# A change to a kernel

A Trainium2 kernel in raw Bass. Each change is traced through the code before it is run; then its result is given, and at the end why.

## The inputs

From the reference program:

~~~python
kernel_name = 'mk_vit_tower_d2_tok_img768_r4_24424e'
~~~

The reference program's inputs, by name, type and shape:

~~~text
x: float32 [64, 3, 64, 64]
L0_tok_ln_gamma: float32 [3840]
L0_tok_ln_beta: float32 [3840]
L0_tok_w: float32 [3840, 192]
L0_tok_b: float32 [192]
L0_attn_w_qkv: float32 [192, 576]
L0_attn_b_qkv: float32 [576]
L0_attn_scale: float32 [12]
L0_attn_w_proj: float32 [192, 192]
L0_attn_b_proj: float32 [192]
L0_ffn_gumbel_weights: float32 [3]
L0_ffn_n1l_g: float32 [192]
L0_ffn_n1l_b: float32 [192]
L0_ffn_n1s_g: float32 [192]
L0_ffn_n1s_b: float32 [192]
L0_ffn_w_qkv: float32 [192, 576]
L0_ffn_w_proj: float32 [192, 192]
L0_ffn_b_proj: float32 [192]
L0_ffn_n2l_g: float32 [192]
L0_ffn_n2l_b: float32 [192]
L0_ffn_n2s_g: float32 [192]
L0_ffn_n2s_b: float32 [192]
L0_ffn_w_fc1: float32 [192, 768]
L0_ffn_b_fc1: float32 [768]
L0_ffn_w_fc2: float32 [768, 192]
L0_ffn_b_fc2: float32 [192]
L1_attn_W_attn: float32 [576, 192]
L1_attn_W_out: float32 [192, 192]
L1_attn_lambda_q1: float32 [8]
L1_attn_lambda_k1: float32 [8]
L1_attn_lambda_q2: float32 [8]
L1_attn_lambda_k2: float32 [8]
L1_ffn_Wg: float32 [192, 4]
L1_ffn_bg: float32 [4]
L1_ffn_We: float32 [4, 192, 8]
L1_ffn_be: float32 [4, 8]
L1_ffn_W1: float32 [4, 8, 192, 768]
L1_ffn_b1: float32 [4, 8, 768]
L1_ffn_W2: float32 [4, 8, 768, 192]
L1_ffn_b2: float32 [4, 8, 192]
~~~

## The kernel

This version passes the check below. Parts that the changes do not touch are left out, as marked.

~~~python
from contextlib import ExitStack
import numpy as np
import concourse.bass as bass
from concourse import mybir
from concourse.alu_op_type import AluOpType as ALU
ACT = mybir.ActivationFunctionType
F32 = mybir.dt.float32
U32 = mybir.dt.uint32
I32 = mybir.dt.int32
F16 = mybir.dt.float16
AX_X = mybir.AxisListType.X
P = 128
B, NCH, IMG, PATCH = 64, 3, 64, 16
SIDE = IMG // PATCH
NTOK = SIDE * SIDE
TOK = B * NTOK
T = TOK // P
TB = P // NTOK
D = 192
HC = D // 2
H, HH, HD = 12, 6, 16
QUAD = 32
QB = QUAD // NTOK
QH = QUAD // HD
HALF = TOK // 2
IB = B // 2
HID = 768
MC = HID // P
NSH = 5
NF = NCH * ((PATCH + 2) ** 2 - 4)
FC, FP = 8, P
SQ = 32
ONPE = 4
BETAS, SQUARES, SQUARES_AT = 4, (5, 7), 256
NPATCH = PATCH * PATCH * NSH * NCH
KEEP = (D, D // 2, D // 3)
G, E, KG, KE = 4, 8, 2, 4
NE = G * E
EPS_LN, EPS_GATE = 1e-5, 1e-6
LAMBDA_INIT = 0.8 - 0.6 * float(np.exp(-0.3 * 12))
KSEL = KG * KE
SLOTS = TOK
W2N = MC * D + MC
AHEAD = 4
STAGE = 2
REST = D - P
W1N = HID + MC // 2 * P
ROWN = D + NE
MAXT = KSEL * T + NE
GROUPS = ((0, 4), (4, 8))
WEIGH = 4
FIRST = 16
CELL = E * E + E
PACK, PACKED = 3, (NE + 1) // 3
NEG = -1.0e30
def tower_order():
    return [
        ("tok", "T", 0), ("pixels", "T", (0, 6)), ("ln", "A", 0), ("put", "A", 0), ("xT", "A", 0), ("pixels", "T", (6, 8)), ("qk", "A", (0, 0)),
        ("tok", "T", 1), ("ln", "A", 1), ("qk", "A", (0, 1)), ("front", "A", (0, 0)), ("put", "A", 1), ("front", "A", (0, 1)), ("xT", "A", 1),
        ("back", "A", (0, 0)), ("qk", "A", (1, 0)), ("back", "A", (0, 1)), ("bias", "A", 0), ("V", "A", 0), ("av", "A", (0, 0)), ("V", "A", 1), ("gumbel", "B", 0), ("av", "A", (0, 1)),
        ("av", "A", (0, 2)), ("av", "A", (0, 3)), ("av", "A", (0, 4)), ("qk", "A", (1, 1)), ("av", "A", (0, 5)), ("ln", "z", 0),
        ("front", "A", (1, 0)), ("put", "z", 0), ("back", "A", (1, 0)), ("front", "A", (1, 1)), ("ln", "B", 0), ("back", "A", (1, 1)),
        ("put", "B", 0), ("av", "A", (1, 0)), ("xT", "B", 0), ("V", "B", 0), ("av", "A", (1, 1)), ("av", "A", (1, 2)), ("qk", "B", (0, 0)),
        ("qk", "B", (0, 1)), ("front", "B", (0, 0)), ("back", "B", (0, 0)), ("av", "A", (1, 3)), ("front", "B", (0, 1)), ("back", "B", (0, 1)),
        ("av", "A", (1, 4)), ("av", "B", (0, 0)), ("av", "A", (1, 5)), ("ln", "z", 1), ("av", "B", (0, 1)), ("put", "z", 1), ("ln", "B", 1),
        ("av", "B", (0, 2)), ("put", "B", 1), ("xT", "B", 1), ("av", "B", (0, 3)), ("av", "B", (0, 4)), ("qk", "B", (1, 0)), ("qk", "B", (1, 1)),
        ("front", "B", (1, 0)), ("av", "B", (0, 5)), ("ln", "M", 0), ("V", "B", 1), ("put", "M", 0), ("xT", "M", 0), ("back", "B", (1, 0)),
        ("lambda", "D", 0), ("front", "B", (1, 1)), ("back", "B", (1, 1)), ("fc1", "M", (0, 0, 3)), ("av", "B", (1, 0)), ("fc1", "M", (0, 1, 3)),
        ("av", "B", (1, 1)), ("fc2", "M", 0), ("fc2", "M", 1), ("ffn", "M", 0), ("ffn", "M", 1), ("fc2", "M", 2), ("ffn", "M", 2), ("fc2", "M", 3),
        ("av", "B", (1, 2)), ("ffn", "M", 3), ("av", "B", (1, 3)), ("ln", "D", 0), ("av", "B", (1, 4)), ("put", "D", 0), ("av", "B", (1, 5)),
        ("ln", "M", 1), ("put", "M", 1), ("xT", "D", 0), ("heads_in", "D", 0), ("xT", "M", 1), ("heads_in", "D", 1), ("fc1", "M", (1, 0, 2)),
        ("scores", "D", 0), ("probs", "D", 0), ("fc1", "M", (1, 0, 1)), ("heads_in", "D", 2), ("fc1", "M", (1, 0, 0)), ("scores", "D", 1),
        ("fc1", "M", (1, 1, 2)), ("heads_out", "D", 0), ("heads_proj", "D", 0), ("scores", "D", 2), ("heads_in", "D", 3), ("heads_add", "D", 0), ("fc1", "M", (1, 1, 1)),
        ("probs", "D", 1), ("probs", "D", 2), ("fc1", "M", (1, 1, 0)), ("scores", "D", 3),
        ("fc2", "M", 4), ("ffn", "M", 4), ("ln", "D", 1), ("heads_out", "D", 1), ("probs", "D", 3), ("put", "D", 1), ("xT", "D", 1), ("heads_proj", "D", 1),
        ("heads_in", "D", 4), ("heads_add", "D", 1), ("fc2", "M", 5), ("scores", "D", 4), ("ffn", "M", 5), ("ln", "D", 2), ("heads_out", "D", 2),
        ("probs", "D", 4), ("put", "D", 2), ("xT", "D", 2), ("heads_proj", "D", 2), ("heads_in", "D", 5), ("heads_add", "D", 2), ("fc2", "M", 6),
        ("scores", "D", 5), ("ffn", "M", 6), ("ln", "D", 3), ("heads_out", "D", 3), ("probs", "D", 5), ("put", "D", 3), ("xT", "D", 3),
        ("heads_proj", "D", 3), ("heads_in", "D", 6), ("heads_add", "D", 3), ("ln", "R", 0), ("fc2", "M", 7), ("scores", "D", 6), ("ffn", "M", 7),
        ("ln", "D", 4), ("heads_out", "D", 4), ("probs", "D", 6), ("put", "D", 4), ("xT", "D", 4), ("heads_proj", "D", 4),
        ("heads_in", "D", 7), ("heads_add", "D", 4), ("norm", "R", 0), ("scores", "D", 7), ("heads_out", "D", 5), ("heads_proj", "D", 5),
        ("heads_add", "D", 5), ("heads_out", "D", 6), ("heads_proj", "D", 6), ("probs", "D", 7), ("gates", "R", 0), ("heads_out", "D", 7),
        ("heads_proj", "D", 7), ("heads_add", "D", 6), ("heads_add", "D", 7), ("ln", "R", 1),
        ("cT", "R", 0), ("places", "R", 0), ("slots", "R", 0), ("norm", "R", 1), ("hot", "R", (0, 2)), ("gates", "R", 1), ("begin", "R", 0),
        ("rows", "R", (0, 2)), ("places", "R", 1), ("hot", "R", (2, 4)), ("rows", "R", (2, 4)), ("slots", "R", 1), ("counts", "R", 0),
        ("cT", "R", 1), ("rows", "R", (4, 8)), ("begin", "R", 1), ("table", "R", 0),
    ]
def pixel_layout():
    order = [(c, i, j) for c in range(NCH) for i in range(-1, PATCH + 1) for j in range(-1, PATCH + 1)
             if not (i in (-1, PATCH) and j in (-1, PATCH))]
    moves = [(0, 0), (0, -1), (0, 1), (-1, 0), (1, 0)]
    rows = np.full((NSH, FC * FP), -1, np.int64)
    for f, (c, i, j) in enumerate(order):
        for v, (di, dj) in enumerate(moves):
            pi, pj = i - di, j - dj
            if 0 <= pi < PATCH and 0 <= pj < PATCH:
                rows[v, f] = (pi * PATCH + pj) * NSH * NCH + v * NCH + c
    return order, rows
def attended(n, s):
    return tuple(4 * n + s - d if 0 <= s - d < 4 else None for d in range(3))
def group(L, n):
    return (n + 3, n + 4) if L == "D" and n else GROUPS[n]
def repeat(ap, axis, n):
    ap = ap.unsqueeze(axis)
    shape = list(ap.shape)
    shape[axis] = n
    return ap.broadcast_to(shape)
def vit_tower(nc, a, out):
    ctx = ExitStack()
    with ctx:
        def sb(name, shape, dtype=F32):
            return ctx.enter_context(nc.sbuf_tensor(name, shape, dtype))
        normed_rows = nc.dram_tensor("normed_rows", (TOK + P, ROWN), F32, kind="Internal").ap()
        sems = {}
        def sem(name):
            if name not in sems:
                sems[name] = ctx.enter_context(nc.semaphore(name))
            return sems[name]
        ident = sb("ident", [P, P])
        ones = sb("ones", [P, P])
        blockmask = sb("blockmask", [P, TB])
        headmask = sb("headmask", [HC, QH])
        selfmask = sb("selfmask", [HC, NTOK])
        tri = sb("tri", [P, E * E])
        fold = sb("fold", [FP, 2 * NSH * FC + FC])
        gamma5 = fold[:, 0:NSH * FC].rearrange("p (v c) -> p v c", v=NSH)
        beta5 = fold[:, NSH * FC:2 * NSH * FC].rearrange("p (v c) -> p v c", v=NSH)
        cnt = fold[:, 2 * NSH * FC:]
        cnt_wide = sb("cnt_wide", [FP, FC, SQ])
        square_rows = sb("square_rows", [P, TOK // 4])
        minus_half = sb("minus_half", [P, T])
        tokb = sb("tokb", [1, D])
        bias = {name: sb(f"bias_{name}", [P, D]) for name in ("A", "B", "M", "BS", "MS")}
        value_bias = sb("value_bias", [HC, 2, P])
        cols_sb = sb("cols_sb", [HC, 26])
        b1_sb = sb("b1_sb", [P, MC])
        gum = sb("gum", [P, 5])
        lamv = sb("lamv", [P, 4, 8])
        lam = sb("lam", [P, 8])
        headfac = sb("headfac", [P, 2, H])
        wab = sb("wab", [P, 2 * 2 * 3 * D])
        weights = {L: wab[0:HC, n * 6 * D:(n + 1) * 6 * D].rearrange("p (k n) -> p k n", k=2) for n, L in enumerate("AB")}
        weights["D"] = sb("wqkvD", [HC, 2, 3 * D])
        wout = {L: sb(f"wout{L}", [HC, 2, D]) for L in "ABS"}
        wout["D"] = sb("woutD", [P, 2, D])
        w1_space = sb("w1_space", [P, 2 * HID])
        w1 = w1_space[0:HC, :].rearrange("p (k m) -> p k m", k=2)
        w2_space = sb("w2_space", [P, W2N])
        w2 = w2_space[:, 0:MC * D].rearrange("p (m d) -> p m d", m=MC)
        w2small = sb("w2small", [P, MC * sum(KEEP)])
        w2s = [w2small[:, MC * sum(KEEP[:i]):MC * sum(KEEP[:i + 1])].rearrange("p (m n) -> p m n", m=MC) for i in range(3)]
        slot1 = sb("slot1", [P, NE])
        prefix = sb("prefix", [P, P])
        steps = sb("steps", [P, T - 1])
        slots_u = sb("slots_u", [P, T, KSEL], U32)
        picks = sb("picks", [P, T, KSEL])
        picks_rows = sb("picks_rows", [P, T, KSEL], F16)
        iota_wide = sb("iota_wide", [P, P, KSEL], F16)
        iota = sb("iota", [P, P])
        less_tok = sb("less_tok", [P, T])
        row_hot = sb("row_hot", [P, T, P, KSEL], F16)
        table_u = sb("table_u", [P, MAXT + 8], U32)
        starts = sb("starts", [P, NE + 2], I32)
        packed = sb("packed", [1, 2, PACKED], I32)
        landed = sb("landed", [1, P], I32)
        first_f = sb("first_f", [P, NE + 1])
        parity = sb("parity", [1, P], I32)
        number_u = sb("number_u", [P, 2], U32)
        fetch_u = sb("fetch_u", [P, 2], U32)
        wr = sb("wr", [HC, 2, G + NE])
        route = sb("route", [P, G + NE])
        b2all = sb("b2all", [NE, D])
        h = sb("h", [P, T, D])
        zx = sb("zx", [P, 2 * T * D])
        z = zx[:, 0:T * D].rearrange("p (t d) -> p t d", t=T)
        xn = zx[:, T * D:2 * T * D].rearrange("p (t d) -> p t d", t=T)
        tile_hot = zx[:].bitcast(F16).rearrange("p (s a) -> p s a", a=MAXT)
        v_space = sb("v_space", [P, T * D + FC])
        V = v_space[:, 0:T * D].rearrange("p (t d) -> p t d", t=T)
        xT = sb("xT", [HC, 2, TOK])
        oT = sb("oT", [HC, 2, 2, P])
        oT_heads = sb("oT_heads", [P, 2, 2, P])
        stats = sb("stats", [P, T, 6])
        mv = sb("mv", [P, T, 2])
        rstd = sb("rstd", [P, T])
        numbers = sb("numbers", [P, T + 1])
        tokst = sb("tokst", [P, T, 4])
        tmpt = sb("tmpt", [P, 2, D])
        colsum = sb("colsum", [P, D])
        cbias = sb("cbias", [P, D])
        smx = sb("smx", [HC, 2, IB])
        ssum = sb("ssum", [HC, 2, IB])
        srec = sb("srec", [HC, 2, IB])
        arena = sb("arena", [P, 24320])
        at = [0]
        def view(parts, n):
            v = arena[0:parts, at[0]:at[0] + n]
            at[0] += n
            return v
        w5 = view(FP, NSH * FC * D).rearrange("p (c v n) -> p c v n", c=FC, v=NSH)
        xf, xsq = [], []
        for n in range(2):
            xf.append(view(FP, FC * HALF).rearrange("p (c t) -> p c t", c=FC))
            xsq.append(view(FP, FC * HALF).rearrange("p (c t) -> p c t", c=FC))
        weff = v_space[0:FP, :].rearrange("p (c n) -> p c n", c=FC)
        foldsum = z[0:FP, 0, :]
        betasum = z[0:FP, 1, :]
        beta_rows = z[:, 2, :]
        beta_wide = zx[0:FP, T * D:T * D + ONPE * FC * SQ].rearrange("p (v c m) -> p v c m", v=ONPE, c=FC)
        at[0] = 0
        qD = view(P, T * D).rearrange("p (t n) -> p t n", t=T)
        prodS = [view(P, H * H * HD) for _ in range(2)]
        prodV = [view(P, H * H * HD) for _ in range(2)]
        scD = [view(P, 2 * H * H) for _ in range(3)]
        mxD = [view(P, 2 * H) for _ in range(3)]
        peff = [view(P, H * H) for _ in range(2)]
        behind_heads = at[0]
        qbd, prob, spread_v, qk = [], [], [], []
        for n in range(2):
            at[0] = n * behind_heads
            qbd += [view(HC, IB * QUAD).rearrange("p (b h i) -> p b h i", b=IB, h=QH) for _ in range(2)]
            prob.append(view(HC, 2 * HALF).rearrange("p (f x) -> p f x", f=2))
            spread_v.append(view(P, T // 2 * H * QUAD).rearrange("p (t h q x) -> p t h q x", t=T // 2, h=H // 2, q=2))
            qk.append(view(HC, 4 * HALF).rearrange("p (o x) -> p o x", o=4))
            if n == 0:
                hT_large = view(P, MC * HALF).rearrange("p (m t) -> p m t", m=MC)
                assert at[0] <= behind_heads
        ptbd = [view(P, H * P).rearrange("p (h b i) -> p h b i", h=H, b=TB) for _ in range(3)]
        behind_attention = at[0]
        at[0] = behind_heads
        hT = [view(P, MC * HALF).rearrange("p (m t) -> p m t", m=MC) for _ in range(3)] + [hT_large]
# ... lines 232 to 268 left out
        def gview(which, part):
            return gparts[which, part]
        bank = [ctx.enter_context(nc.psum_tensor(f"bank{i}", [P, 512], F32)) for i in range(8)]
# ... lines 272 to 275 left out
        def use(b, *key):
            uses[key] = (b, used[b])
            used[b] += 1
        def claim(*key):
            b, k = uses[key]
            if k:
                nc.tensor.wait_ge(free[b], k)
            return bank[b]
        def filled(eng, *key):
            b, k = uses[key]
            eng.wait_ge(full[b], k + 1)
            return bank[b]
        def was_read(eng, *key):
            b, k = uses[key]
            eng.wait_ge(free[b], k + 1)
        def full_of(*key):
            return full[uses[key][0]]
        def free_of(*key):
            return free[uses[key][0]]
        ORDER = tower_order()
        def plan(step, L, n):
            if step == "tok" and n == 0:
                for t in range(T):
                    use(t, "tok", t)
            elif step == "xT":
                for k in range(2):
                    use((k if n == 0 or L != "D" else 2 if n < 4 else 0), L, "xT", n, k)
            elif step == "qk":
                half, f = n
                for o in (f, 2 + f):
                    use(2 + o // 2, L, "qk", half, o)
            elif step == "V":
                for t in range(4 * n, 4 * n + 4):
                    use(t % 2, L, "V", t)
            elif step == "front":
                half, f = n
                use(2 + f, L, "score", half, f)
            elif step == "av":
                t, q, p = attended(*n)
                if t is not None:
# ... lines 316 to 320 left out
                if p is not None:
                    use(7, L, "proj", p)
            elif step == "bias":
                use(7, "bias")
            elif step == "fc1":
                half, part, i = n
# ... lines 327 to 330 left out
            elif step == "heads_in":
                use(4 + n % 2, L, "qk", n)
                use(6, L, "V", n)
            elif step == "heads_out":
# ... lines 335 to 358 left out
        def load(eng, lot, dst, src):
            lots[lot] = lots.get(lot, 0) + 16
            eng.dma_start(dst, src).then_inc(sem(f"in_{lot}"), 16)
        LOT = {"fold": 16, "const": 16 * 4, "late": 16 * 6, "A": 16 * 2, "B": 16 * 2, "D": 16 * 2, "mlp": 16 * 2, "small": 16 * 10, "tokb": 16,
               "route": 16 * 2}
        def loaded(eng, lot):
            eng.wait_ge(sem(f"in_{lot}"), LOT[lot])
        halves = "(k p) n -> p k n"
        def load_expert(eng, u, e):
            one = bass.ds(e, 1)
            eng.dma_start(mo_w1[u], a["moe_w1"][one].rearrange("o p n -> p (o n)")).then_inc(sem(f"in_expert{u}"), 16)
            eng.dma_start(mo_w2[u], a["moe_w2"][one].rearrange("o p n -> p (o n)")).then_inc(sem(f"in_expert{u}"), 16)
        def expert_start(eng, e, least):
            return eng.value_load(starts[0:1, bass.ds(e, 1)], min_val=least, max_val=MAXT)
        block = ctx.enter_context(nc.Block())
        @block.sync
        def _(sp):
# ... lines 376 to 392 left out
            for L in "ABM":
                load(sp, "small", bias[L][:], a[f"bias{L}"].broadcast_to([P, D]))
            load(sp, "small", b2all[:], a["moe_b2"])
            load(sp, "small", route[:], a["route"].broadcast_to([P, G + NE]))
# ... lines 397 to 421 left out
        COL = {"bqkA": 0, "n1l": 4, "n1s": 8, "n2l": 12, "n2s": 16, "scaleA": 20, "bvA": 22}
        @block.gpsimd
        def _(pool):
            step = [0]
            def link(ins):
                step[0] += 1
                ins.then_inc(sem("pool_step"), 1)
                pool.wait_ge(sem("pool_step"), step[0])
# ... lines 430 to 433 left out
            def widen_count():
                loaded(pool, "fold")
                nc.gpsimd.tensor_copy(cnt_wide[:], repeat(cnt, 2, SQ)).then_inc(sem("cnt_widened"), 1)
            def tok_rstd(n):
                s = slice(4 * n, 4 * n + 4)
                pool.wait_ge(sem("tokvar"), n + 1)
                nc.gpsimd.tensor_tensor(out=tokst[:, s, 3:4].rearrange("p t o -> p (t o)"), in0=tokst[:, s, 2:3].rearrange("p t o -> p (t o)"), in1=minus_half[:, s],
                                        op=ALU.pow).then_inc(sem("tokrstd"), 1)
            def gumbel():
                loaded(pool, "small")
                loaded(pool, "B")
# ... lines 445 to 447 left out
                def times(dst, src, g, p0, p1):
                    link(nc.gpsimd.tensor_scalar(out=dst, in0=src, scalar1=gum[p0:p1, g:g + 1], scalar2=None, op0=ALU.mult))
# ... lines 450 to 453 left out
                for L in "BM":
                    for c0, c1, g in ((0, KEEP[2], 4), (KEEP[2], KEEP[1], 3), (KEEP[1], D, 0)):
                        times(bias[L + "S"][:, c0:c1], bias[L][:, c0:c1], g, 0, P)
                for i in range(3):
                    nc.gpsimd.tensor_scalar(out=w2s[i][:], in0=w2[:, :, 0:KEEP[i]], scalar1=gum[:, i:i + 1], scalar2=None, op0=ALU.mult).then_inc(sem("small_weights"), 1)
            ln = [0]
            def ln_rstd(L, n):
                s = slice(*group(L, n))
                ln[0] += 1
                pool.wait_ge(sem("ln_stats"), ln[0])
                link(nc.gpsimd.tensor_scalar(out=rstd[:, s], in0=mv[:, s, 1:2].rearrange("p t o -> p (t o)"), scalar1=EPS_LN, scalar2=None, op0=ALU.add))
                nc.gpsimd.tensor_tensor(out=rstd[:, s], in0=rstd[:, s], in1=minus_half[:, s], op=ALU.pow).then_inc(sem("ln_rstd"), 1)
            def clear_values(n):
                for t in range(*GROUPS[n]):
                    filled(pool, "tok", t)
                nc.gpsimd.memset(spread_v[n], 0.0).then_inc(sem("values_clear"), 1)
            def add_bias(L, n):
                if n == 0:
                    loaded(pool, "small")
                if L == "A":
                    pool.wait_ge(sem("bias_made"), 1)
                by = bias[L + "S"] if L in "BM" and n else bias[L]
                res = h if L == "A" else z
                for t in range(4 * n, 4 * n + 4):
                    pool.wait_ge(sem(f"normed_{L}"), t + 1)
                    nc.gpsimd.tensor_tensor(out=res[:, t, :], in0=res[:, t, :], in1=by[:], op=ALU.add).then_inc(sem(f"biased_{L}"), 1)
            def weigh(t):
                pool.wait_ge(sem("D_probs"), t + 1)
                was_read(pool, "D", "V", t)
                if t >= 2:
                    pool.wait_ge(full_of("D", "oT", t - 2), uses["D", "oT", t - 2][1] + 1)
                p = peff[t % 2].rearrange("p (a b) -> p b a", a=H)
                v = V[:, t, :].rearrange("p (b x) -> p b x", x=HD)
                o = prodV[t % 2].rearrange("p (b a x) -> p b a x", a=H, x=HD)
                for b in range(0, H, H // WEIGH):
                    s = slice(b, b + H // WEIGH)
                    nc.gpsimd.tensor_tensor(out=o[:, s], in0=repeat(p[:, s], 3, HD), in1=repeat(v[:, s], 2, H), op=ALU.mult).then_inc(sem("D_weighed"), 1)
            def zero_rows():
                was_read(pool, "fc2", T - 1)
                nc.gpsimd.memset(cmpa[:, 0:4 * G * CELL], 0.0).then_inc(sem("compare_clear"), 1)
                nc.gpsimd.memset(padrow, 0.0).then_inc(sem("pad_ready"), 1)
            widen_count()
            for step_name, L, n in ORDER:
                if step_name == "tok":
                    tok_rstd(n)
                elif step_name == "xT" and L == "A":
                    clear_values(n)
                    if n == 1:
                        loaded(pool, "late")
                        nc.gpsimd.tensor_copy(iota_wide[:], repeat(iota[:], 2, KSEL)).then_inc(sem("iota_widened"), 1)
                elif step_name == "ln":
                    ln_rstd(L, n)
                    if L == "R" and n == 0:
                        zero_rows()
                elif step_name == "put" and L in "BM":
                    add_bias(L, n)
                elif step_name == "V" and L == "A":
                    add_bias(L, n)
                elif step_name == "gumbel":
                    gumbel()
                elif step_name == "probs":
                    weigh(n)
# ... lines 516 to 568 left out
        def _(act):
            def square(n, c0, c1):
                for c in range(c0, c1):
                    act.wait_ge(sem(f"in_later{c}" if n else f"in_pixels{c}"), 16)
                    nc.scalar.activation(xsq[n][:, c], xf[n][:, c], ACT.Square).then_inc(sem("squares"), 1)
            def store_squares(n):
                act.wait_ge(sem("square_sums"), n + 1)
                nc.scalar.activation(square_rows[:, n * P:(n + 1) * P], bank[SQUARES[n]][:, SQUARES_AT:SQUARES_AT + P], ACT.Copy).then_inc(sem("square_rows"), 1)
# ... lines 577 to 584 left out
            AFFINE = {"A": None, "B": (COL["n1l"], COL["n1s"]), "M": (COL["n2l"], COL["n2s"]), "D": None}
            def transposed(L, n):
                t0, t1 = group(L, n)
                for k in range(2):
# ... lines 589 to 595 left out
                    if AFFINE[L]:
                        c = AFFINE[L][n] + k
                        ins = nc.scalar.activation(dst, ps[0:HC, :], ACT.Identity, scale=cols_sb[:, c:c + 1], bias=cols_sb[:, c + 2:c + 3])
                    else:
                        ins = nc.scalar.activation(dst, ps[0:HC, :], ACT.Copy)
                    ins.then_inc(free_of(L, "xT", n, k), 1)
            def transposed_rows(t0, t1):
                for t in range(t0, t1):
                    ps = filled(act, "R", "xT", t)
                    nc.scalar.activation(xT[:, :, t * P:(t + 1) * P], ps[0:HC, 0:2 * P].rearrange("p (k x) -> p k x", k=2), ACT.Copy).then_inc(free_of("R", "xT", t), 1)
            def gate_exps(g):
                act.wait_ge(sem("gate_shifted"), 2 * g + 1)
                nc.scalar.activation(gview("E", "d"), gview("E", "d"), ACT.Exp).then_inc(sem("gate_exp"), 1)
                act.wait_ge(sem("gate_shifted"), 2 * g + 2)
                nc.scalar.activation(gview("G", "d"), gview("G", "d"), ACT.Exp).then_inc(sem("gate_exp"), 1)
            def number_rows(t0, t1):
                for t in range(t0, t1):
                    act.wait_ge(sem("row_hot"), t + 1)
                    hot = row_hot[:, t, :, :].rearrange("p x k -> p (x k)")
                    nc.scalar.activation(hot, hot, ACT.Copy, scale=less_tok[:, t:t + 1]).then_inc(sem("row_numbers"), 1)
            def chosen_columns(t0, t1):
                ps = filled(act, "cT", t0)
                nc.scalar.activation(cT[:, t0:t1, :].rearrange("p t x -> p (t x)"), ps[0:NE, 0:(t1 - t0) * P], ACT.Copy).then_inc(free_of("cT", t0), 1)
            def sums_begin(t0, t1):
                for t in range(t0, t1, 2):
                    ps = filled(act, "y0", t)
                    nc.scalar.activation(y[:, t:t + 2, :].rearrange("p t d -> p (t d)"), ps[:, 0:2 * D], ACT.Copy).then_inc(free_of("y0", t), 1)
            def store_qk(L, n, f):
                for o in (f, 2 + f):
                    ps = filled(act, L, "qk", n, o)
                    if L == "A":
                        ins = nc.scalar.activation(qk[n][:, o, :], ps[0:HC, :], ACT.Identity, bias=cols_sb[:, COL["bqkA"] + o:COL["bqkA"] + o + 1])
                    else:
                        ins = nc.scalar.activation(qk[n][:, o, :], ps[0:HC, :], ACT.Copy)
                    ins.then_inc(free_of(L, "qk", n, o), 1)
            def store_v(L, n):
                for t in range(4 * n, 4 * n + 4):
                    ps = filled(act, L, "V", t)
                    v = ps[:, 0:D].rearrange("p (h q x) -> p h q x", q=2, x=HD)
                    if L == "A" and t == 4 * n:
                        act.wait_ge(sem("values_clear"), n + 1)
                    nc.scalar.activation(spread_v[n][:, t - 4 * n, :, 0, 0:HD], v[:, :, 0, :], ACT.Copy)
                    nc.scalar.activation(spread_v[n][:, t - 4 * n, :, 1, HD:2 * HD], v[:, :, 1, :], ACT.Copy).then_inc(free_of(L, "V", t), 1)
            def exps(L, n, f):
                if L == "A":
                    act.wait_ge(sem("A_shifted"), 2 * n + f + 1)
                else:
                    was_read(act, L, "score", n, f)
                p = prob[n][:, f, :]
                nc.scalar.activation(p, p, ACT.Exp, scale={"A": 1.0, "B": HD ** -0.5}[L]).then_inc(sem(f"{L}_exp"), 1)
            def attend(L, n, s):
                _, q, _ = attended(n, s)
                if q is not None:
                    ps = filled(act, L, "oT", q)
                    k = turn[L, q]
                    if k >= 2:
                        act.wait_ge(full_of(*by_turn[k - 2][:1], "proj", by_turn[k - 2][1]), uses[by_turn[k - 2][0], "proj", by_turn[k - 2][1]][1] + 1)
                    nc.scalar.activation(oT[:, k % 2, :, :].rearrange("p k x -> p (k x)"), ps[0:HC, 0:2 * P], ACT.Copy).then_inc(free_of(L, "oT", q), 1)
            def widen_bias():
                c = COL["bvA"]
                for k in range(2):
                    nc.scalar.activation(value_bias[:, k, :], ones[0:HC, :], ACT.Copy, scale=cols_sb[:, c + k:c + k + 1]).then_inc(sem("bias_wide"), 1)
            def hidden(n, part, i):
                for m in range(3 * part, 3 * part + 3):
                    ps = filled(act, "fc1", i, m)
                    nc.scalar.activation(hT[i][:, m, :], ps[:, :], ACT.Gelu, bias=b1_sb[:, m:m + 1]).then_inc(free_of("fc1", i, m), 1)
            def store_qv(t):
                ps = filled(act, "D", "qk", t)
                nc.scalar.activation(qD[:, t, :], ps[:, 0:D], ACT.Copy).then_inc(sem("D_queries"), 1)
                ps = filled(act, "D", "V", t)
                nc.scalar.activation(V[:, t, :], ps[:, 0:D], ACT.Copy).then_inc(free_of("D", "V", t), 1)
            def head_exps(t):
                act.wait_ge(sem("D_shifted"), t + 1)
                nc.scalar.activation(scD[t % 3], scD[t % 3], ACT.Exp, scale=(HD // 2) ** -0.5).then_inc(sem("D_exp"), 1)
            def store_heads(q):
                ps = filled(act, "D", "oT", q)
                if q >= 2:
                    act.wait_ge(full_of("D", "proj", q - 2), uses["D", "proj", q - 2][1] + 1)
                nc.scalar.activation(oT_heads[:, q % 2, :, :].rearrange("p k x -> p (k x)"), ps[:, 0:2 * P], ACT.Copy).then_inc(free_of("D", "oT", q), 1)
            loaded(act, "small")
            act.wait_ge(sem("ones_set"), 2)
            for step_name, L, n in ORDER:
                if step_name == "tok" and n == 1:
                    store_squares(1)
                elif step_name == "xT":
                    transposed(L, n)
                elif step_name == "qk":
                    store_qk(L, *n)
                elif step_name == "V":
                    store_v(L, n)
                elif step_name == "bias":
                    widen_bias()
                elif step_name == "front":
                    exps(L, *n)
                elif step_name == "av":
                    attend(L, *n)
                elif step_name == "fc1":
# ... lines 693 to 712 left out
            def expert(e, first, end):
                u = e % AHEAD
                if e and e + AHEAD - 1 < NE:
                    act.wait_ge(full[0], first + moe_base[0])
                    load_expert(act, (u + AHEAD - 1) % AHEAD, e + AHEAD - 1)
                b1 = mo_w2[u][:, MC * D:W2N]
                act.wait_ge(sem(f"in_expert{u}"), 32 * (e // AHEAD + 1))
                with act.Fori(first, end) as i:
                    act.wait_ge(full[0], i + moe_base[0])
                    for m in range(MC):
                        act.wait_ge(full[2 + m], i + (moe_base[2 + m] + 1))
                        nc.scalar.activation(mo_hT[:, m, :], bank[2 + m][:, 0:P], ACT.Gelu, bias=b1[:, m:m + 1]).then_inc(free[2 + m], 1)
            act.wait_ge(sem("table_ready"), 1)
            first, end = expert_start(act, 0, 0), expert_start(act, 1, 1)
# ... lines 727 to 731 left out
        def _(dve):
            step = [0]
            def link(ins):
                step[0] += 1
                ins.then_inc(sem("dve_step"), 1)
                dve.wait_ge(sem("dve_step"), step[0])
# ... lines 738 to 740 left out
            def beta_part(c):
                if c:
                    dve.wait_ge(sem("beta_step"), c)
                    ins = stt(out=betasum, in0=w5[:, c, ONPE, :], scalar=beta5[:, ONPE, c:c + 1], in1=betasum, op0=ALU.mult, op1=ALU.add)
                else:
                    ins = ts(out=betasum, in0=w5[:, c, ONPE, :], scalar1=beta5[:, ONPE, c:c + 1], scalar2=None, op0=ALU.mult)
                ins.then_inc(sem("beta_step"), 1)
            def fold_part(c):
                dve.wait_ge(sem("weff"), c + 1)
                if c:
                    dve.wait_ge(sem("fold_step"), c)
                    ins = tt(out=foldsum, in0=foldsum, in1=weff[:, c, 0:D], op=ALU.add)
                else:
                    ins = nc.vector.tensor_copy(foldsum, weff[:, c, 0:D])
                ins.then_inc(sem("fold_step"), 1)
# ... lines 756 to 772 left out
            def tokenize(n):
                if n == 0:
                    filled(dve, "tok", 0)
                    filled(dve, "tok", 1)
                    nc.vector.tensor_copy(cbias[:], bank[0][:, 256:256 + D])
                    link(nc.vector.tensor_copy(colsum[:], bank[1][:, 256:256 + D]))
                s = slice(4 * n, 4 * n + 4)
                for t in range(4 * n, 4 * n + 4):
                    ps = filled(dve, "tok", t)
                    ins = nc.vector.tensor_copy(tokst[:, t, 0:2], ps[:, D:D + 2])
                link(ins)
# ... lines 784 to 788 left out
                for t in range(4 * n, 4 * n + 5):
                    if t < 4 * n + 4:
                        ps = bank[uses["tok", t][0]]
                        stt(out=tmpt[:, t % 2, :], in0=colsum[:], scalar=tokst[:, t, 0:1], in1=ps[:, 0:D], op0=ALU.mult, op1=ALU.subtract).then_inc(free_of("tok", t), 1)
                    if t > 4 * n:
                        q = t - 1
                        was_read(dve, "tok", q)
                        link(stt(out=h[:, q, :], in0=tmpt[:, q % 2, :], scalar=tokst[:, q, 3:4], in1=cbias[:], op0=ALU.mult, op1=ALU.add))
            ln = {}
            def ln_stats(L, n):
                src = h if L == "R" else STREAMS[L][0]
# ... lines 800 to 814 left out
                ins.then_inc(sem("ln_stats"), 1)
                ln[L, n] = len(ln) + 1
            STREAMS = {"A": (h, xn), "z": (h, z), "B": (z, xn), "M": (z, xn), "D": (h, xn)}
            def layernorm(L, n):
                src, dst = STREAMS[L]
                dve.wait_ge(sem("ln_rstd"), ln[L, n])
                for t in range(*group(L, n)):
                    ts(out=dst[:, t, :], in0=src[:, t, :], scalar1=mv[:, t, 0:1], scalar2=rstd[:, t:t + 1],
                       op0=ALU.subtract, op1=ALU.mult).then_inc(sem(f"normed_{L}"), 1)
            def spread(L, n, f):
                was_read(dve, L, "qk", n, f)
                for hh in range(QH):
                    ins = ts(out=qbd[2 * n + f][:, :, hh, :], in0=qk[n][:, f, :].rearrange("p (b i) -> p b i", i=NTOK),
                             scalar1=headmask[:, hh:hh + 1], scalar2=None, op0=ALU.mult)
                ins.then_inc(sem(f"{L}_spread"), 1)
            def softmax_front(L, n, f):
                ps = filled(dve, L, "score", n, f)
                sc = ps[0:HC, :].rearrange("p (b j) -> p b j", j=NTOK)
                p = prob[n][:, f, :].rearrange("p (b j) -> p b j", j=NTOK)
                if L == "A":
                    stt(out=p, in0=sc, scalar=cols_sb[:, COL["scaleA"] + f:COL["scaleA"] + f + 1], in1=repeat(selfmask[:], 1, IB), op0=ALU.mult, op1=ALU.add).then_inc(free_of(L, "score", n, f), 1)
                    was_read(dve, L, "score", n, f)
                    sc = p
                link(nc.vector.reduce_max(smx[:, f, :], sc, AX_X))
                tt(out=p, in0=sc, in1=repeat(smx[:, f, :], 2, NTOK), op=ALU.subtract).then_inc(sem("A_shifted") if L == "A" else free_of(L, "score", n, f), 1)
            def softmax_back(L, n, f):
                p = prob[n][:, f, :].rearrange("p (b j) -> p b j", j=NTOK)
                dve.wait_ge(sem(f"{L}_exp"), 2 * n + f + 1)
                link(nc.vector.reduce_sum(ssum[:, f, :], p, AX_X))
                link(nc.vector.reciprocal(srec[:, f, :], ssum[:, f, :]))
                tt(out=p, in0=p, in1=repeat(srec[:, f, :], 2, NTOK), op=ALU.mult).then_inc(sem(f"{L}_probs"), 1)
# ... lines 846 to 860 left out
            def add_ffn(t):
                dve.wait_ge(sem("biased_M"), t + 1)
                ps = filled(dve, "fc2", t)
                tt(out=z[:, t, :], in0=ps[:, 0:D], in1=z[:, t, :], op=ALU.add).then_inc(free_of("fc2", t), 1)
                was_read(dve, "fc2", t)
                link(tt(out=h[:, t, :], in0=z[:, t, :], in1=h[:, t, :], op=ALU.add))
# ... lines 867 to 906 left out
            def top_gates(which, R, n, order):
                chosen, d, mx = gview(which, "sel"), gview(which, "d"), gview(which, "mx")
                dve.wait_ge(sem("gate_exp"), order)
                link(tt(out=d, in0=d, in1=chosen, op=ALU.mult))
                link(nc.vector.reduce_sum(mx, d, AX_X))
                link(nc.vector.reciprocal(mx, mx))
                link(tt(out=d, in0=d, in1=repeat(mx, 2, n), op=ALU.mult))
                link(stt(out=d, in0=d, scalar=EPS_GATE, in1=d, op0=ALU.is_ge, op1=ALU.mult))
            def normalize_rows(n):
                dve.wait_ge(sem("ln_rstd"), ln["R", n])
                for t in range(*GROUPS[n]):
                    ts(out=xrow[:, t, 0:D], in0=h[:, t, :], scalar1=mv[:, t, 0:1], scalar2=rstd[:, t:t + 1],
                       op0=ALU.subtract, op1=ALU.mult).then_inc(sem("normed_R"), 1)
            def gates(g, t0, t1):
                R = t1 - t0
# ... lines 922 to 943 left out
            def slots(g, t0, t1):
                R = t1 - t0
# ... lines 946 to 956 left out
            def rows_hot(t0, t1):
                dve.wait_ge(sem("iota_widened"), 1)
                for t in range(t0, t1):
                    tt(out=row_hot[:, t, :, :], in0=iota_wide[:], in1=repeat(picks_rows[:, t, :], 1, P), op=ALU.is_equal).then_inc(sem("row_hot"), 1)
            def choose(t0, t1):
                for t in range(t0, t1):
                    ins = nc.vector.max(out=top8[:, t, :], in_=key[:, t, :])
                link(ins)
                link(ts(out=slots_u[:, t0:t1, :], in0=top8[:, t0:t1, :], scalar1=1.0, scalar2=None, op0=ALU.subtract))
# ... lines 966 to 985 left out
            def number_tokens(part, c0, c1):
                ps = filled(dve, "table", part)
                link(ts(out=padding[:, c0:c1], in0=ps[:, 0:c1 - c0], scalar1=0.0, scalar2=numbers[:, 0:1], op0=ALU.is_equal, op1=ALU.mult))
                stt(out=table_u[:, c0:c1], in0=ps[:, 0:c1 - c0], scalar=float(TOK), in1=padding[:, c0:c1], op0=ALU.add, op1=ALU.add).then_inc(free_of("table", part), 1)
                was_read(dve, "table", part)
# ... lines 991 to 1005 left out
            def head_scores(t):
                dve.wait_ge(sem("D_queries"), t + 1)
                ps = filled(dve, "D", "qk", t)
                q = qD[:, t, :].rearrange("p (h x) -> p h x", h=H)
                k = ps[:, D:2 * D].rearrange("p (h x) -> p h x", h=H)
                pr = prodS[t % 2].rearrange("p (a b x) -> p a b x", a=H, b=H)
                tt(out=pr, in0=repeat(k, 1, H), in1=repeat(q, 2, H), op=ALU.mult).then_inc(free_of("D", "qk", t), 1)
                was_read(dve, "D", "qk", t)
                sc, mx = scD[t % 3], mxD[t % 3]
                link(nc.vector.reduce_sum(sc.rearrange("p (s y) -> p y s", s=2), prodS[t % 2].rearrange("p (y s x) -> p y s x", s=2, x=HD // 2), AX_X))
# ... lines 1016 to 1018 left out
            def head_probs(q):
                sc, mx = scD[q % 3], mxD[q % 3]
                sc3 = sc.rearrange("p (s x) -> p s x", x=H)
                dve.wait_ge(sem("D_exp"), q + 1)
                link(nc.vector.reduce_sum(mx, sc3, AX_X))
                link(nc.vector.reciprocal(mx, mx))
                link(tt(out=mx, in0=mx, in1=headfac[:].rearrange("p s h -> p (s h)"), op=ALU.mult))
                link(tt(out=sc3, in0=sc3, in1=repeat(mx, 2, H), op=ALU.mult))
                if q >= 2:
                    dve.wait_ge(sem("D_weighed"), WEIGH * (q - 1))
                tt(out=peff[q % 2], in0=sc[:, 0:H * H], in1=sc[:, H * H:2 * H * H], op=ALU.add).then_inc(sem("D_probs"), 1)
            def add_heads(q):
                ps = filled(dve, "D", "proj", q)
                tt(out=h[:, q, :], in0=ps[:, 0:D], in1=h[:, q, :], op=ALU.add).then_inc(free_of("D", "proj", q), 1)
            for step_name, L, n in ORDER:
                if step_name == "tok":
                    tokenize(n)
                elif step_name == "ln":
                    ln_stats(L, n)
                elif step_name == "put":
                    layernorm(L, n)
                elif step_name == "qk":
                    loaded(dve, "small")
                    spread(L, *n)
                elif step_name == "bias":
                    loaded(dve, "small")
                    ps = filled(dve, "bias")
                    tt(out=bias["A"][:], in0=ps[:, 0:D], in1=bias["A"][:], op=ALU.add).then_inc(free_of("bias"), 1)
                    was_read(dve, "bias")
                    dve.sem_inc(sem("bias_made"), 1)
                elif step_name == "front":
                    softmax_front(L, *n)
                elif step_name == "back":
                    softmax_back(L, *n)
                elif step_name == "av":
                    attend(L, *n)
                elif step_name == "ffn":
# ... lines 1056 to 1085 left out
            def stage_rows(i):
                dve.wait_ge(sem("rows_in"), i * 16 + 16)
                dve.wait_ge(full[1], i + moe_base[1])
                nc.vector.tensor_copy(mo_gates[:, bass.ds(i % 4 * NE, NE)], mo_stage[:, bass.ds(i % STAGE * ROWN + D, NE)])
                nc.vector.tensor_copy(mo_x[:, D:2 * P], mo_stage[:, bass.ds(i % STAGE * ROWN + P, REST)])
                nc.vector.tensor_copy(mo_x[:, 0:D], mo_stage[:, bass.ds(i % STAGE * ROWN, D)]).then_inc(sem("rows_staged"), 1)
            def take_columns(i):
                dve.wait_ge(full[1], i + (moe_base[1] + 1))
                nc.vector.tensor_copy(mo_xT.rearrange("p k t -> p (k t)"), bank[1][:, 0:2 * P]).then_inc(free[1], 1)
# ... lines 1095 to 1119 left out
        def _(pe):
            mm = nc.tensor.matmul
            pe.wait_ge(sem("ones_set"), 2)
            def tokens(n, c):
                pe.wait_ge(sem("weff"), c + 1)
                pe.wait_ge(sem(f"in_later{c}" if n else f"in_pixels{c}"), 16)
                for t in range(*GROUPS[n]):
                    ps = claim("tok", t) if c == 0 else bank[t]
                    at = (t - 4 * n) * P
                    mm(ps[:, 0:D + 1], xf[n][:, c, at:at + P], weff[:, c, :], start=(c == 0), stop=(c == FC - 1))
            def squares(n, c):
                pe.wait_ge(sem("squares"), squared[n, c])
                for q in range(4):
                    ins = mm(bank[SQUARES[n]][q * SQ:(q + 1) * SQ, SQUARES_AT:SQUARES_AT + P], cnt_wide[:, c, :], xsq[n][:, c, q * P:(q + 1) * P],
                             start=(n == 0 and c == 0), stop=(c == FC - 1), skip_group_check=True)
                if c == FC - 1:
                    ins.then_inc(sem("square_sums"), 1)
            squared = {(0, c): c + 1 for c in range(FC)} | {(1, c): FC + c + 1 for c in range(FC)}
            def betas(c):
                pe.wait_ge(sem(f"in_filters{c}"), 16)
                for v in range(ONPE):
                    ins = mm(bank[BETAS][v * SQ:(v + 1) * SQ, 0:D], beta_wide[:, v, c, :], w5[:, c, v, :], start=(c == 0), stop=(c == FC - 1), skip_group_check=True)
                if c == FC - 1:
                    ins.then_inc(sem("beta_sums"), 1)
            def square_columns(n):
                pe.wait_ge(sem("square_rows"), n + 1)
                for t in range(*GROUPS[n]):
                    q = (t - 4 * n) * SQ
                    mm(bank[t][:, D + 1:D + 2], square_rows[q:q + 1, n * P:(n + 1) * P], ones[q:q + 1, 0:1], start=False, stop=True, skip_group_check=True).then_inc(full_of("tok", t), 1)
            def tokenize():
                pe.wait_ge(sem("means_column"), 1)
# ... lines 1151 to 1165 left out
            def later_pixels(c0, c1):
                for c in range(c0, c1):
                    tokens(1, c)
                    squares(1, c)
                if c1 == FC:
                    loaded(pe, "const")
            def transposes(L, n):
                t0, t1 = group(L, n)
                for k in range(2):
                    ps = bank[uses[L, "xT", n, k][0]] if k and t1 - t0 == 1 else claim(L, "xT", n, k)
                    for t in range(t0, t1):
                        j = k if t1 - t0 == 1 else t - t0
                        if k == 0:
                            pe.wait_ge(sem(f"normed_{L}"), t + 1)
                        ins = nc.tensor.transpose(ps[0:HC, j * P:(j + 1) * P], xn[:, t, k * HC:(k + 1) * HC], ident[:])
                    ins.then_inc(full_of(L, "xT", n, k), 1)
            def queries_keys(L, n, f):
                W = weights[L]
                loaded(pe, L)
                for k in range(2):
                    was_read(pe, L, "xT", n, k)
                for o in (f, 2 + f):
                    ps = claim(L, "qk", n, o)
                    for k in range(2):
                        ins = mm(ps[0:HC, :], W[:, k, o * HC:(o + 1) * HC], xT[:, k, n * HALF:(n + 1) * HALF], start=(k == 0), stop=(k == 1))
                    ins.then_inc(full_of(L, "qk", n, o), 1)
            def values(L, n):
                W = weights[L]
                loaded(pe, L)
                for k in range(2):
                    was_read(pe, L, "xT", n, k)
                for t in range(4 * n, 4 * n + 4):
                    ps = claim(L, "V", t)
                    for k in range(2):
                        ins = mm(ps[:, 0:D], xT[:, k, t * P:(t + 1) * P], W[:, k, 2 * D:3 * D], start=(k == 0), stop=(k == 1))
                    ins.then_inc(full_of(L, "V", t), 1)
            def scores(L, n, f):
                pe.wait_ge(sem(f"{L}_spread"), 2 * n + f + 1)
                was_read(pe, L, "qk", n, 2 + f)
                ps = claim(L, "score", n, f)
                for b in range(IB):
                    for r in range(0, HC, QUAD):
                        ins = mm(ps[r:r + QUAD, b * NTOK:(b + 1) * NTOK], qbd[2 * n + f][r:r + QUAD, b, :, :].rearrange("p h i -> p (h i)"),
                                 qk[n][r:r + QUAD, 2 + f, b * NTOK:(b + 1) * NTOK], start=True, stop=True)
                ins.then_inc(full_of(L, "score", n, f), 1)
            def attend(L, n, s):
# ... lines 1212 to 1236 left out
            def make_bias():
                loaded(pe, "A")
                pe.wait_ge(sem("bias_wide"), 2)
                ps = claim("bias")
                for k in range(2):
                    ins = mm(ps[:, 0:D], value_bias[:, k, :], wout["A"][:, k, :], start=(k == 0), stop=(k == 1))
                ins.then_inc(full_of("bias"), 1)
            def hidden(n, part, i):
                for k in range(2):
                    was_read(pe, "M", "xT", n, k)
                if n == 0:
                    loaded(pe, "mlp")
                p0, p1, ks = ((0, HC, (1,)), (KEEP[2], KEEP[1], (0,)), (0, KEEP[2], (0,)), (0, HC, (0, 1)))[i]
                for m in range(3 * part, 3 * part + 3):
                    ps = claim("fc1", i, m)
                    for k in ks:
                        ins = mm(ps[:, :], w1[p0:p1, k, m * P:(m + 1) * P], xT[p0:p1, k, n * HALF:(n + 1) * HALF], start=(i >= 2 and k == 0), stop=(k == ks[-1]), skip_group_check=(i < 2))
                    ins.then_inc(full_of("fc1", i, m), 1)
# ... lines 1255 to 1269 left out
            def heads_in(t):
                loaded(pe, "D")
                W = weights["D"]
                for k in range(2):
                    was_read(pe, "D", "xT", max(t - 3, 0), k)
                for name, c0, c1 in (("qk", 0, 2 * D), ("V", 2 * D, 3 * D)):
                    ps = claim("D", name, t)
                    for k in range(2):
                        ins = mm(ps[:, 0:c1 - c0], xT[:, k, t * P:(t + 1) * P], W[:, k, c0:c1], start=(k == 0), stop=(k == 1))
                    ins.then_inc(full_of("D", name, t), 1)
            def heads_out(q):
                pe.wait_ge(sem("D_weighed"), WEIGH * (q + 1))
                ps = claim("D", "oT", q)
                for b in range(H):
                    mm(ps[:, 0:P], prodV[q % 2][:, b * D:b * D + P], ident[:], start=(b == 0), stop=(b == H - 1))
                for b in range(H):
                    r = b % 2 * REST
                    ins = mm(ps[r:r + REST, P:2 * P], prodV[q % 2][:, b * D + P:(b + 1) * D], ident[:], start=(b < 2), stop=(b >= H - 2))
                ins.then_inc(full_of("D", "oT", q), 1)
            def heads_proj(q):
                was_read(pe, "D", "oT", q)
                ps = claim("D", "proj", q)
                for k in range(2):
                    ins = mm(ps[:, 0:D], oT_heads[:, q % 2, k, :], wout["D"][:, k, :], start=(k == 0), stop=(k == 1))
                ins.then_inc(full_of("D", "proj", q), 1)
# ... lines 1295 to 1309 left out
            def places(g, t0, t1):
                if g == 0:
                    loaded(pe, "late")
                pe.wait_ge(sem("chosen"), g + 1)
                ps = claim("place", g)
                mm(ps[:, 0:(t1 - t0) * NE], ones[:], earlier[:, t0:t1, :], start=True, stop=False)
                mm(ps[:, 0:(t1 - t0) * NE], prefix[:], sel[:, t0:t1, :], start=False, stop=True).then_inc(full_of("place", g), 1)
            def chosen_columns(t0, t1):
                pe.wait_ge(sem("chosen"), GROUPS.index((t0, t1)) + 1)
                ps = claim("cT", t0)
                for t in range(t0, t1):
                    ins = nc.tensor.transpose(ps[0:NE, (t - t0) * P:(t - t0 + 1) * P], xrow[:, t, D:ROWN], ident[:])
                ins.then_inc(full_of("cT", t0), 1)
            def sums_begin(t0, t1):
                was_read(pe, "cT", t0)
                for t in range(t0, t1, 2):
                    ps = claim("y0", t)
                    for q in range(2):
                        was_read(pe, "D", "proj", t + q)
                    mm(ps[:, 0:2 * D], ident[:], h[:, t:t + 2, :].rearrange("p t d -> p (t d)"), start=True, stop=False)
                    for q in range(2):
                        ins = mm(ps[:, q * D:(q + 1) * D], cT[:, t + q, :], b2all[:], start=False, stop=(q == 1))
                    ins.then_inc(full_of("y0", t), 1)
            def three_starts(j):
                return pe.value_load(packed[0:1, 1, j:j + 1], min_val=0, max_val=MAXT * (P * P + P + 1))
            for step_name, L, n in ORDER:
                if step_name == "tok" and n == 0:
                    tokenize()
                elif step_name == "pixels":
                    later_pixels(*n)
                elif step_name == "tok":
                    square_columns(1)
                elif step_name == "xT":
                    transposes(L, n)
                elif step_name == "qk":
                    queries_keys(L, *n)
                elif step_name == "V":
                    values(L, n)
                elif step_name == "bias":
                    make_bias()
                elif step_name == "front":
                    scores(L, *n)
                elif step_name == "av":
                    attend(L, *n)
                elif step_name == "fc1":
# ... lines 1355 to 1391 left out
            def transpose_rows(i):
                pe.wait_ge(sem("rows_staged"), i + 1)
                for k in range(2):
                    ins = nc.tensor.transpose(bank[1][:, k * P:(k + 1) * P], mo_x[:, k * P:(k + 1) * P], ident[:])
                ins.then_inc(full[1], 1)
            held += [three_starts(j) for j in range(8, PACKED)]
            def tile_start(e):
                v = held[e // PACK]
                return pe.snap(v % P if e % PACK == 0 else v // P % P if e % PACK == 1 else v // (P * P))
# ... lines 1401 to 1429 left out
def kernel(**inputs):
# ... lines 1431 to 1440 left out
    def by_shift(a):
        a = np.concatenate([a, np.zeros((1,) + a.shape[1:], a.dtype)])
        return a[rows]
    w5 = by_shift(i["L0_tok_w"]).reshape(NSH, FC, FP, D).transpose(1, 2, 0, 3)
    arr = {
# ... lines 1446 to 1453 left out
        "woutD": np.stack([i["L1_attn_W_out"].T[:P], np.tile(i["L1_attn_W_out"].T[P:], (2, 1))], 1),
# ... lines 1455 to 1469 left out
    arr["iota"] = np.tile(np.arange(P, dtype=f32)[None], (P, 1))
    arr["slot1"] = np.tile((np.arange(NE) * SLOTS + 1.0).astype(f32)[None], (P, 1))
    arr["prefix"] = (np.arange(P)[:, None] < np.arange(P)[None, :]).astype(f32)
    arr["steps"] = np.tile((np.arange(1, T) * P).astype(f32)[None], (P, 1))
    arr["tri"] = np.tile(np.where(np.arange(E)[None, :] < np.arange(E)[:, None], 0.0, np.finfo(f32).tiny).astype(f32).reshape(1, E * E), (P, 1))
    arr["tokb"] = i["L0_tok_b"][None]
    for name, b in (("A", i["L0_attn_b_proj"]), ("B", i["L0_ffn_b_proj"]), ("M", i["L0_ffn_b_fc2"])):
        arr[f"bias{name}"] = b[None]
    arr["route"] = np.concatenate([i["L1_ffn_bg"], i["L1_ffn_be"].reshape(NE)])[None]
    colv = np.zeros((HC, 26), f32)
# ... lines 1480 to 1488 left out
    aps = {k: nc.dram_tensor(f"in_{k}_dram", arrays[f"in_{k}_dram"].shape, F32, kind="ExternalInput").ap() for k in arr}
    out = nc.dram_tensor("out_0_dram", (TOK + P, D), F32, kind="ExternalOutput").ap()
# ... lines 1491 to 1494 left out
~~~

## The check

Each version is built for the chip and then run in the instruction-level simulator with its race detector on. The run must end, and the outputs must be finite and agree with the reference within bounds. A version can fail by a data race, a semaphore race, a deadlock, NaN or inf, wrong values, a read of memory that it has not written, or a refusal by the build. The simulator fills memory that was never written with NaN and refuses most reads of bytes that still belong to an earlier tile.

## Change 1, to the kernel above

~~~diff
--- before.py
+++ after.py
@@ -56,9 +56,9 @@
 def tower_order():
     return [
         ("tok", "T", 0), ("pixels", "T", (0, 6)), ("ln", "A", 0), ("put", "A", 0), ("xT", "A", 0), ("pixels", "T", (6, 8)), ("qk", "A", (0, 0)),
-        ("tok", "T", 1), ("ln", "A", 1), ("qk", "A", (0, 1)), ("front", "A", (0, 0)), ("put", "A", 1), ("front", "A", (0, 1)), ("xT", "A", 1),
-        ("back", "A", (0, 0)), ("qk", "A", (1, 0)), ("back", "A", (0, 1)), ("bias", "A", 0), ("V", "A", 0), ("av", "A", (0, 0)), ("V", "A", 1), ("gumbel", "B", 0), ("av", "A", (0, 1)),
-        ("av", "A", (0, 2)), ("av", "A", (0, 3)), ("av", "A", (0, 4)), ("qk", "A", (1, 1)), ("av", "A", (0, 5)), ("ln", "z", 0),
+        ("qk", "A", (0, 1)), ("front", "A", (0, 0)), ("front", "A", (0, 1)), ("bias", "A", 0), ("V", "A", 0), ("back", "A", (0, 0)), ("tok", "T", 1),
+        ("back", "A", (0, 1)), ("ln", "A", 1), ("av", "A", (0, 0)), ("put", "A", 1), ("av", "A", (0, 1)), ("xT", "A", 1), ("V", "A", 1),
+        ("gumbel", "B", 0), ("av", "A", (0, 2)), ("qk", "A", (1, 0)), ("av", "A", (0, 3)), ("av", "A", (0, 4)), ("qk", "A", (1, 1)), ("av", "A", (0, 5)), ("ln", "z", 0),
         ("front", "A", (1, 0)), ("put", "z", 0), ("back", "A", (1, 0)), ("front", "A", (1, 1)), ("ln", "B", 0), ("back", "A", (1, 1)),
         ("put", "B", 0), ("av", "A", (1, 0)), ("xT", "B", 0), ("V", "B", 0), ("av", "A", (1, 1)), ("av", "A", (1, 2)), ("qk", "B", (0, 0)),
         ("qk", "B", (0, 1)), ("front", "B", (0, 0)), ("back", "B", (0, 0)), ("av", "A", (1, 3)), ("front", "B", (0, 1)), ("back", "B", (0, 1)),
~~~

### Trace

1. The diff has one hunk, in `tower_order()`, which the tensor, vector, scalar and GpSimd queues and `plan` walk.
   - `("tok","T",1)` moves from just after `("qk","A",(0,0))` to after `("back","A",(0,0))`. It touches banks 4..7, `square_rows`, `tokst`, `tmpt`, `h` and `tokvar`/`tokrstd`.
   - `("ln","A",1)`, `("put","A",1)` and `("xT","A",1)` move later with it. They touch `mv`, `rstd`, `xn` and banks 0/1.
   - `("bias","A",0)` and `("V","A",0)` move ahead of `tok 1`. They touch bank 7, `bias_made`, banks 0/1, `spread_v[0]` and `biased_A`.
   - `("V","A",1)`, `("gumbel","B",0)`, `("qk","A",(1,0))` and the `av A (0,s)` steps are interleaved anew.

2. Half-0 attention before `tok 1`: which banks does it need? `qk (0,f)` uses `2 + o // 2` for o = f, 2+f, so banks 2 and 3. `front (0,f)` uses bank `2 + f`. Those banks hold tok 2 and tok 3, whose `free_of("tok", t)` increments come in `tokenize(0)` on the vector queue, before any of these steps. `xT A 0` takes banks 0 and 1, freed the same way. These steps can proceed.

3. Do the half-0 buffers overlay pixels that half 1 still needs? `w5` holds 5·8·192 = 7680 floats of `arena`. The n = 0 attention views are qbd 2·1024, prob 1024, spread_v 4·6·2·32 = 1536 and qk 2048, ending at 6656. The later pixels `xf[1]` start at 7680 + 4096 + 4096 = 15872. The half-0 views stay inside `w5`, so they miss those pixels.

4. Bank 7 at `bias`. At `tok` with n = 0, `plan` runs `use(t, "tok", t)` for all t = 0..7, so tok 7 takes bank 7 and `used[7]` is at least 1. Later `use(7, "bias")` records k of at least 1. The steps planned between are xT, qk and front of A, which take banks 0..3. Part of `plan` is left out, but another use of bank 7 there could only raise k. With k = 1, `claim("bias")` on the tensor queue does `nc.tensor.wait_ge(free[b], k)`, which is `free[7] >= 1`.

5. Who raises `free[7]` to 1? The reader of tok 7 does, in `tokenize(n)`: `stt(out=tmpt[...], ..., in1=ps[:, 0:D], ...).then_inc(free_of("tok", t), 1)`. The loop is `for t in range(4 * n, 4 * n + 5)`, with the read under `if t < 4 * n + 4`. Trip n = 0 frees banks 0, 1, 2, 3; trip n = 1 frees 4, 5, 6, 7. So `free[7]` first rises in the vector queue's `("tok","T",1)` step.

6. Where does the vector queue stand then? Its new order is tok 0, ln A 0, put A 0, qk (0,0), qk (0,1), front (0,0), front (0,1), bias, back (0,0), tok 1. Its `bias` step does `ps = filled(dve, "bias")`, which is `full[7] >= k + 1 = 2`, before it can reach `tok 1`. `make_bias` would supply that second increment with `ins.then_inc(full_of("bias"), 1)`, but only after its own claim has passed. The tensor queue waits for `free[7] >= 1`, the vector queue waits for `full[7] >= 2`, and each awaited increment lies behind the other's wait.

7. Could another increment fill either count? The first increment of `full[7]` is in `square_columns(1)`: `.then_inc(full_of("tok", t), 1)` for t = 7. On the tensor queue that belongs to `("tok","T",1)`, now behind `bias`. So even `full[7] = 1` is not reached. `squares(1, c)` writes bank 7 at columns 256..383 but signals `square_sums`, which does not satisfy either wait. In the original order `tok 1` preceded `bias` on both queues, so tok 7 was read first.

8. The other engines do not break the cycle. Scalar runs `widen_bias()`, giving `bias_wide` = 2, then stops in `store_v("A", 0)` at `filled(act, "A", "V", 0)`, because `values` is behind `make_bias` on the tensor queue. `store_squares(1)` sits behind that, leaving the later `square_rows` unwritten. GpSimd stops in `add_bias("A", 0)` at `pool.wait_ge(sem("bias_made"), 1)`. That increment is the vector queue's `dve.sem_inc(sem("bias_made"), 1)`, after its blocked wait. `tok_rstd(1)` is behind it as well.

9. The remaining moves, `xT A 1`, `V A 1`, `gumbel`, `qk (1,0)` and the `av` steps, all lie after the blocked point. `attend` is partly left out, but no `av` step is reached. `clear_values(1)` waits for tok 4..7 to be full and also lies beyond it.

10. Weighing: the early accesses to banks 0..3 and the half-0 arena views raise no fault that comes first. The bank 7 cycle needs no timing coincidence, since every queue waits in program order on increments placed later. The forecast is a hang at `("bias","A",0)`, with tensor on `free[7]` and vector on `full[7]`.

Verdict before the run: it deadlocks (chance of passing: 2 in 100).

### Result

The version deadlocked.

~~~text
DeadlockException: Deadlock detected!
simulate(): machine quiescent with 14 timeline(s) still parked — deadlock:
  Core 0: DVE waits for PE, PE waits for DVE.
  The program has branches, so an instruction said to be still to come may never run.
  Core 0: DVE is stuck at I-2670 (TensorTensor, kernel.py:1046): bank7_full (Sem107) is 0 and must be >= 2. PE I-4197 (Matmult, kernel.py:1242) would add 1, but comes 1 instruction after I-4196, where PE is stuck; 57 more instructions would add to it.
  Core 0: PE is stuck at I-4196 (Matmult, kernel.py:1242): bank7_free (Sem115) is 0 and must be >= 1. DVE I-2670 (TensorTensor, kernel.py:1046) would add 1, but DVE is stuck at it; 57 more instructions would add to it.
  Core 0: ACT is stuck at I-574 (EventSemaphore, just before kernel.py:637): bank0_full (Sem100) is 2 and must be >= 3. PE I-4203 (Matmult, kernel.py:1200) would add 1, but comes 5 instructions after I-4196, where PE is stuck; 66 more instructions would add to it.
  Core 0: SP is stuck at I-107 (DMACopy, kernel.py:369): bank1_free (Sem109) is 2 and must be >= 27. ACT I-579 (Activation, kernel.py:638) would add 1, but comes 4 instructions after I-574, where ACT is stuck; 32 more instructions would add to it.
  Core 0: PL is stuck at I-161 (EventSemaphore, just before kernel.py:479): bias_made (Sem166) is 0 and must be >= 1. DVE I-2672 (EventSem
~~~

## Trying a fix

Steps 4 to 7 found this fault: PE at `claim("bias")` needs bank7_free >= 1, while DVE needs bank7_full >= 2 ahead of `tok 1`. A repair can give the early `bias` a bank already released; moving `bias` alone would block GpSimd's `V A 0` ahead of `tok_rstd(1)`.

~~~diff
--- before.py
+++ after.py
@@ -322,5 +322,5 @@
                     use(7, L, "proj", p)
             elif step == "bias":
-                use(7, "bias")
+                use(0, "bias")
             elif step == "fc1":
                 half, part, i = n
~~~

Bank 0 has been released by tok 0 and by `xT A 0`, so `bias` needs nothing from `tok 1`; `V A 0` then claims the bank after the vector read. Bank 7 keeps tok 7 and its accumulation bits until `square_columns(1)`. The counts follow from `use`. The remaining risk is a fault in the moved `av` steps, whose code is partly left out, or a hidden dependence on bank 0's counts. A pass is likely. Chance of passing: 86 in 100.

The patched version passed the check.

The pass confirms that the early `bias` runs in bank 0 with the later counts intact, and that the moved `av` steps hid no fault. It does not show the patched version on a chip. The patch cures the circular wait and keeps the whole new order. It gives up one overlap: `V A 0` for t = 0 now claims bank 0 only after the vector engine has read `bias`.

## Why change 1 failed

The deciding rule comes from the code: `claim` asks for the release of a bank's previous use, and each engine meets its waits in program order, so that release must not stand behind a wait that needs the claim. Before the change, `("tok", "T", 1)` stood ahead of `("bias", "A", 0)` in the shared order, so tok 7 was filled and read first. A chip would hang too: the Trainium skill, under Debugging Trainium Hangs, gives an unsatisfiable set of semaphore waits as a usual cause.

The trace in hindsight. The forecast was right. Steps 4 to 7 decided it, and they hold. The recounts agree: the half-0 views end at 6656, `xf[1]` starts at 15872, and bank 0's full count of 2 against 3 matches tok, xT, then V. The failing run settles step 4's doubt about the left-out part of `plan`, since its waits name 1 and 2. It also bears out the stops that step 8 gives for ACT and GpSimd. Steps 2, 3 and 9 named no second fault, and the pass of the patched version, which keeps the new order, showed none. Step 3 counts only the n = 0 views: the shared `ptbd`, whose uses lie in left-out lines, starts at 18632 and so lies over parts of `xf[1]` and `xsq[1]`. The new order still keeps every `av` step behind `("tok", "T", 1)`.

To carry over. When steps of an order shared by several queues are moved, list each pair of a bank's claim and its earlier user in which either one moved, and check on every queue that the earlier user's fill and read still stand ahead of the new claim and of the waits on it. Do the same for plain semaphores such as `bias_made`, which can block an engine ahead of work that others need.
